# Gather issue on the GpSimd queue: limit on outstanding indirect DMAs

A Trainium2 kernel in raw Bass, reviewed for correctness before it was run.

## The reference

~~~python
import numpy as np
import jax
import jax.numpy as jnp
def _softmax(x, axis=-1):
    return jax.nn.softmax(x, axis=axis)
def _gelu(x):
    return jax.nn.gelu(x, approximate=True)
def _silu(x):
    return jax.nn.silu(x)
def _sigmoid(x):
    return jax.nn.sigmoid(x)
def _layernorm(x, axis=-1, eps=1e-05):
    m = jnp.mean(x, axis=axis, keepdims=True)
    v = jnp.var(x, axis=axis, keepdims=True)
    return (x - m) / jnp.sqrt(v + eps)
def _scatter_add(tgt, idx, src, axis=0):
    return tgt.at[idx].add(src)
def _segment_sum(src, seg, n):
    return jax.ops.segment_sum(src, seg, n)
kernel_name = 'mk_dlrm_tower_d1_rec_r8_516cde'
def setup_inputs(seed: int=0):
    np.random.seed(seed)
    _w = jnp.asarray
    def _rec_inputs():
        import jax
        import jax.numpy as jnp
        _tk = jax.random.key(seed)
        dense_ctx = jax.random.normal(jax.random.fold_in(_tk, 190), (512, 16), jnp.float32)
        ids = jnp.stack([jax.random.randint(jax.random.fold_in(_tk, 200 + f), (512,), 0, v, jnp.int32) for f, v in enumerate([1000, 1000, 1250, 1000, 1000, 125000, 12500, 1000, 12500, 125000, 125000, 12500, 1000, 1000, 1250, 1250, 12500, 1000, 12500, 12500, 1250, 1000, 1000, 1000, 12500, 1250, 1000, 1250, 1000, 1000, 1000, 1000, 1000, 1000, 1250, 1250, 1000, 1000, 12500, 1000])], axis=1)
        tbl_0 = 0.05 * jax.random.normal(jax.random.fold_in(_tk, 500 + 0), (1000, 64), jnp.float32)
        tbl_1 = 0.05 * jax.random.normal(jax.random.fold_in(_tk, 500 + 1), (1000, 64), jnp.float32)
        tbl_2 = 0.05 * jax.random.normal(jax.random.fold_in(_tk, 500 + 2), (1250, 64), jnp.float32)
        tbl_3 = 0.05 * jax.random.normal(jax.random.fold_in(_tk, 500 + 3), (1000, 64), jnp.float32)
        tbl_4 = 0.05 * jax.random.normal(jax.random.fold_in(_tk, 500 + 4), (1000, 64), jnp.float32)
        tbl_5 = 0.05 * jax.random.normal(jax.random.fold_in(_tk, 500 + 5), (125000, 64), jnp.float32)
        tbl_6 = 0.05 * jax.random.normal(jax.random.fold_in(_tk, 500 + 6), (12500, 64), jnp.float32)
        tbl_7 = 0.05 * jax.random.normal(jax.random.fold_in(_tk, 500 + 7), (1000, 64), jnp.float32)
        tbl_8 = 0.05 * jax.random.normal(jax.random.fold_in(_tk, 500 + 8), (12500, 64), jnp.float32)
        tbl_9 = 0.05 * jax.random.normal(jax.random.fold_in(_tk, 500 + 9), (125000, 64), jnp.float32)
        tbl_10 = 0.05 * jax.random.normal(jax.random.fold_in(_tk, 500 + 10), (125000, 64), jnp.float32)
        tbl_11 = 0.05 * jax.random.normal(jax.random.fold_in(_tk, 500 + 11), (12500, 64), jnp.float32)
        tbl_12 = 0.05 * jax.random.normal(jax.random.fold_in(_tk, 500 + 12), (1000, 64), jnp.float32)
        tbl_13 = 0.05 * jax.random.normal(jax.random.fold_in(_tk, 500 + 13), (1000, 64), jnp.float32)
        tbl_14 = 0.05 * jax.random.normal(jax.random.fold_in(_tk, 500 + 14), (1250, 64), jnp.float32)
        tbl_15 = 0.05 * jax.random.normal(jax.random.fold_in(_tk, 500 + 15), (1250, 64), jnp.float32)
        tbl_16 = 0.05 * jax.random.normal(jax.random.fold_in(_tk, 500 + 16), (12500, 64), jnp.float32)
        tbl_17 = 0.05 * jax.random.normal(jax.random.fold_in(_tk, 500 + 17), (1000, 64), jnp.float32)
        tbl_18 = 0.05 * jax.random.normal(jax.random.fold_in(_tk, 500 + 18), (12500, 64), jnp.float32)
        tbl_19 = 0.05 * jax.random.normal(jax.random.fold_in(_tk, 500 + 19), (12500, 64), jnp.float32)
        tbl_20 = 0.05 * jax.random.normal(jax.random.fold_in(_tk, 500 + 20), (1250, 64), jnp.float32)
        tbl_21 = 0.05 * jax.random.normal(jax.random.fold_in(_tk, 500 + 21), (1000, 64), jnp.float32)
        tbl_22 = 0.05 * jax.random.normal(jax.random.fold_in(_tk, 500 + 22), (1000, 64), jnp.float32)
        tbl_23 = 0.05 * jax.random.normal(jax.random.fold_in(_tk, 500 + 23), (1000, 64), jnp.float32)
        tbl_24 = 0.05 * jax.random.normal(jax.random.fold_in(_tk, 500 + 24), (12500, 64), jnp.float32)
        tbl_25 = 0.05 * jax.random.normal(jax.random.fold_in(_tk, 500 + 25), (1250, 64), jnp.float32)
        tbl_26 = 0.05 * jax.random.normal(jax.random.fold_in(_tk, 500 + 26), (1000, 64), jnp.float32)
        tbl_27 = 0.05 * jax.random.normal(jax.random.fold_in(_tk, 500 + 27), (1250, 64), jnp.float32)
        tbl_28 = 0.05 * jax.random.normal(jax.random.fold_in(_tk, 500 + 28), (1000, 64), jnp.float32)
        tbl_29 = 0.05 * jax.random.normal(jax.random.fold_in(_tk, 500 + 29), (1000, 64), jnp.float32)
        tbl_30 = 0.05 * jax.random.normal(jax.random.fold_in(_tk, 500 + 30), (1000, 64), jnp.float32)
        tbl_31 = 0.05 * jax.random.normal(jax.random.fold_in(_tk, 500 + 31), (1000, 64), jnp.float32)
        tbl_32 = 0.05 * jax.random.normal(jax.random.fold_in(_tk, 500 + 32), (1000, 64), jnp.float32)
        tbl_33 = 0.05 * jax.random.normal(jax.random.fold_in(_tk, 500 + 33), (1000, 64), jnp.float32)
        tbl_34 = 0.05 * jax.random.normal(jax.random.fold_in(_tk, 500 + 34), (1250, 64), jnp.float32)
        tbl_35 = 0.05 * jax.random.normal(jax.random.fold_in(_tk, 500 + 35), (1250, 64), jnp.float32)
        tbl_36 = 0.05 * jax.random.normal(jax.random.fold_in(_tk, 500 + 36), (1000, 64), jnp.float32)
        tbl_37 = 0.05 * jax.random.normal(jax.random.fold_in(_tk, 500 + 37), (1000, 64), jnp.float32)
        tbl_38 = 0.05 * jax.random.normal(jax.random.fold_in(_tk, 500 + 38), (12500, 64), jnp.float32)
        tbl_39 = 0.05 * jax.random.normal(jax.random.fold_in(_tk, 500 + 39), (1000, 64), jnp.float32)
        _rk = jax.random.fold_in(_tk, 7)
        W_top1 = 0.0354441 * jax.random.normal(jax.random.fold_in(_tk, 801), (796, 512), jnp.float32)
        W_top2 = 0.0441942 * jax.random.normal(jax.random.fold_in(_tk, 802), (512, 256), jnp.float32)
        W_top3 = 0.0625 * jax.random.normal(jax.random.fold_in(_tk, 803), (256, 1), jnp.float32)
        b_top1 = jnp.zeros((512,), jnp.float32)
        b_top2 = jnp.zeros((256,), jnp.float32)
        return (dense_ctx, ids, tbl_0, tbl_1, tbl_2, tbl_3, tbl_4, tbl_5, tbl_6, tbl_7, tbl_8, tbl_9, tbl_10, tbl_11, tbl_12, tbl_13, tbl_14, tbl_15, tbl_16, tbl_17, tbl_18, tbl_19, tbl_20, tbl_21, tbl_22, tbl_23, tbl_24, tbl_25, tbl_26, tbl_27, tbl_28, tbl_29, tbl_30, tbl_31, tbl_32, tbl_33, tbl_34, tbl_35, tbl_36, tbl_37, tbl_38, tbl_39, W_top1, b_top1, W_top2, b_top2, W_top3)
    dense_ctx, ids, tbl_0, tbl_1, tbl_2, tbl_3, tbl_4, tbl_5, tbl_6, tbl_7, tbl_8, tbl_9, tbl_10, tbl_11, tbl_12, tbl_13, tbl_14, tbl_15, tbl_16, tbl_17, tbl_18, tbl_19, tbl_20, tbl_21, tbl_22, tbl_23, tbl_24, tbl_25, tbl_26, tbl_27, tbl_28, tbl_29, tbl_30, tbl_31, tbl_32, tbl_33, tbl_34, tbl_35, tbl_36, tbl_37, tbl_38, tbl_39, W_top1, b_top1, W_top2, b_top2, W_top3 = _rec_inputs()
    def _L0_rec_setup():
        import jax, jax.numpy as jnp
        import numpy as np
        def _pair_indices(num_fields):
            i_idx, j_idx = np.triu_indices(num_fields, k=1)
            return (jnp.asarray(i_idx), jnp.asarray(j_idx))
        key = jax.random.key(seed)
        k1, k2 = jax.random.split(key)
        B, F, D = (256, 40, 64)
        P = F * (F - 1) // 2
        x = jax.random.normal(k1, (B, F, D), dtype=jnp.float32)
        W = jax.random.normal(k2, (P, D, D), dtype=jnp.float32) * (1.0 / np.sqrt(D))
        return {'x': x, 'W': W}
    _L0_rec_all = _L0_rec_setup()
    _L0_rec_in = {k: v for k, v in _L0_rec_all.items() if k in ('W',)}
    del _L0_rec_all
    return {'dense_ctx': dense_ctx, 'ids': ids, 'tbl_0': tbl_0, 'tbl_1': tbl_1, 'tbl_2': tbl_2, 'tbl_3': tbl_3, 'tbl_4': tbl_4, 'tbl_5': tbl_5, 'tbl_6': tbl_6, 'tbl_7': tbl_7, 'tbl_8': tbl_8, 'tbl_9': tbl_9, 'tbl_10': tbl_10, 'tbl_11': tbl_11, 'tbl_12': tbl_12, 'tbl_13': tbl_13, 'tbl_14': tbl_14, 'tbl_15': tbl_15, 'tbl_16': tbl_16, 'tbl_17': tbl_17, 'tbl_18': tbl_18, 'tbl_19': tbl_19, 'tbl_20': tbl_20, 'tbl_21': tbl_21, 'tbl_22': tbl_22, 'tbl_23': tbl_23, 'tbl_24': tbl_24, 'tbl_25': tbl_25, 'tbl_26': tbl_26, 'tbl_27': tbl_27, 'tbl_28': tbl_28, 'tbl_29': tbl_29, 'tbl_30': tbl_30, 'tbl_31': tbl_31, 'tbl_32': tbl_32, 'tbl_33': tbl_33, 'tbl_34': tbl_34, 'tbl_35': tbl_35, 'tbl_36': tbl_36, 'tbl_37': tbl_37, 'tbl_38': tbl_38, 'tbl_39': tbl_39, 'W_top1': W_top1, 'b_top1': b_top1, 'W_top2': W_top2, 'b_top2': b_top2, 'W_top3': W_top3, 'L0_rec_W': _L0_rec_in['W']}
def reference(dense_ctx, ids, tbl_0, tbl_1, tbl_2, tbl_3, tbl_4, tbl_5, tbl_6, tbl_7, tbl_8, tbl_9, tbl_10, tbl_11, tbl_12, tbl_13, tbl_14, tbl_15, tbl_16, tbl_17, tbl_18, tbl_19, tbl_20, tbl_21, tbl_22, tbl_23, tbl_24, tbl_25, tbl_26, tbl_27, tbl_28, tbl_29, tbl_30, tbl_31, tbl_32, tbl_33, tbl_34, tbl_35, tbl_36, tbl_37, tbl_38, tbl_39, W_top1, b_top1, W_top2, b_top2, W_top3, L0_rec_W):
    import jax
    import jax.numpy as jnp
    def _L0_rec_ref(x, W):
        import jax, jax.numpy as jnp
        import numpy as np
        def _pair_indices(num_fields):
            i_idx, j_idx = np.triu_indices(num_fields, k=1)
            return (jnp.asarray(i_idx), jnp.asarray(j_idx))
        B, F, D = x.shape
        i_idx, j_idx = _pair_indices(F)
        vi = x[:, i_idx, :]
        vj = x[:, j_idx, :]
        viW = jnp.einsum('bpd,pde->bpe', vi, W)
        out = jnp.einsum('bpe,bpe->bp', viW, vj)
        return out
    e = jnp.stack([tbl_0[ids[:, 0]], tbl_1[ids[:, 1]], tbl_2[ids[:, 2]], tbl_3[ids[:, 3]], tbl_4[ids[:, 4]], tbl_5[ids[:, 5]], tbl_6[ids[:, 6]], tbl_7[ids[:, 7]], tbl_8[ids[:, 8]], tbl_9[ids[:, 9]], tbl_10[ids[:, 10]], tbl_11[ids[:, 11]], tbl_12[ids[:, 12]], tbl_13[ids[:, 13]], tbl_14[ids[:, 14]], tbl_15[ids[:, 15]], tbl_16[ids[:, 16]], tbl_17[ids[:, 17]], tbl_18[ids[:, 18]], tbl_19[ids[:, 19]], tbl_20[ids[:, 20]], tbl_21[ids[:, 21]], tbl_22[ids[:, 22]], tbl_23[ids[:, 23]], tbl_24[ids[:, 24]], tbl_25[ids[:, 25]], tbl_26[ids[:, 26]], tbl_27[ids[:, 27]], tbl_28[ids[:, 28]], tbl_29[ids[:, 29]], tbl_30[ids[:, 30]], tbl_31[ids[:, 31]], tbl_32[ids[:, 32]], tbl_33[ids[:, 33]], tbl_34[ids[:, 34]], tbl_35[ids[:, 35]], tbl_36[ids[:, 36]], tbl_37[ids[:, 37]], tbl_38[ids[:, 38]], tbl_39[ids[:, 39]]], axis=1)
    z = _L0_rec_ref(e, L0_rec_W)
    z = z.reshape(z.shape[0], -1)
    h = jnp.concatenate([z, dense_ctx], axis=1)
    h = jnp.maximum(h @ W_top1 + b_top1, 0.0)
    h = jnp.maximum(h @ W_top2 + b_top2, 0.0)
    y = h @ W_top3
    return y
_drawn_inputs = setup_inputs
def setup_inputs(seed=0):
    import zlib
    import numpy as np
    out = dict(_drawn_inputs(seed))
    spreads = {'b_top1': (0.0, 0.1), 'b_top2': (0.0, 0.1)}
    factors = {}
    for name, (base, spread) in spreads.items():
        noise = np.random.default_rng([zlib.crc32(name.encode()), seed]).standard_normal(out[name].shape)
        drawn = base * np.exp(spread * noise) if base else spread * noise
        out[name] = jnp.asarray(drawn.astype(out[name].dtype))
    for name, factor in factors.items():
        out[name] = (out[name] * factor).astype(out[name].dtype)
    return out
~~~

## The kernel before

This version passed the check below.

~~~python
from contextlib import ExitStack
import numpy as np
import concourse.bass as bass
from concourse import mybir
ALU = mybir.AluOpType
ACT = mybir.ActivationFunctionType
F32 = mybir.dt.float32
F32R = mybir.dt.float32r
I32 = mybir.dt.int32
P = 128
B = 512
BT = B // P
F = 40
D = 64
NP = F // 2
N_DENSE = 16
N1, N2 = 512, 256
M1, M2 = N1 // P, N2 // P
ONE_HOT_PAIRS = (0, 2)
ONE_HOT_FIELDS = (0, 1, 3, 4)
TABLE_ROWS = 1000
TK = 8
CHUNK = 8
W_SLOTS = 6
Y_SLOTS = 3
G_UNITS = 12
ROW_SLOTS = 6
ROUND = 4
BANK_ROUNDS = 8
SUM_LAG = 3
MIX_SLOTS = 2
LEADS = {2: 0, 3: 1, 4: 1, 5: 1, 6: 2}
LEAD = 3
PARTIAL_PAIRS = 2
PARTIAL_EVERY = 6
def plan_order():
    one_hot, others = list(ONE_HOT_FIELDS), [f for f in range(F) if f not in ONE_HOT_FIELDS]
    return [(one_hot if p // 2 in ONE_HOT_PAIRS else others).pop(0) for p in range(F)]
ORDER = plan_order()
GATHERED = [k for k in range(NP) if k not in ONE_HOT_PAIRS]
LOOKED_UP = [2 * k + h for k in ONE_HOT_PAIRS for h in range(2)]
def plan_units():
    units, first = [], {}
    for k in range(1, NP):
        first[k] = len(units)
        cross = [("cross", m, k) for m in range(k)]
        if k % 4 == 3:
            cross.insert(min(k, 6), ("inner", k // 4))
        units += cross
    return units, first
UNITS, FIRST = plan_units()
STEPS = len(UNITS)
CHUNKS = -(-STEPS // CHUNK)
ROUNDS = -(-STEPS // ROUND)
BANKS = -(-ROUNDS // BANK_ROUNDS)
LAST_UNITS = STEPS - ROUND * BANK_ROUNDS * (BANKS - 1)
assert LAST_UNITS <= ROUND and STEPS == 195
FIRST_LATE = 2 * PARTIAL_PAIRS
DENSE_ROW = 4
INNER_AT = {u[1]: s for s, u in enumerate(UNITS) if u[0] == "inner"}
def pairs_of(s):
    unit = UNITS[s]
    if unit[0] == "cross":
        _, m, k = unit
        return [(h, h, hh, 2 * m + h, 2 * k + hh) for h in range(2) for hh in range(2)]
    a = 4 * unit[1]
    return [(1 - n % 2, n // 2, n % 2, 2 * (a + n) + 1 - n % 2, 2 * (a + n) + n % 2) for n in range(4)]
def w_columns(s, bank, half):
    at = bank if UNITS[s][0] == "inner" else half
    return slice(D * at, D * at + D)
def z_row(s, bank, half):
    r = s // ROUND
    return r // BANK_ROUNDS, 32 * (s % ROUND) + 4 * (r % BANK_ROUNDS) + 2 * bank + half
def plan_jobs():
    jobs_at = [[] for _ in range(STEPS)]
    jobs_at[0] = [("look", 0), ("look", 1), ("turn", 1)]
    for k in range(2, NP):
        at = FIRST[k] - LEADS.get(k, LEAD)
        jobs_at[at] += [("look", 2 * k), ("look", 2 * k + 1)] if k in ONE_HOT_PAIRS else [("turn", k)]
    for q, s in INNER_AT.items():
        jobs_at[max(FIRST[4 * q + 3], s - 4)].append(("mix", q))
    for pair in range(PARTIAL_PAIRS):
        start = ROUND * BANK_ROUNDS * 2 * (pair + 1) + SUM_LAG + 4
        for m in range(M1):
            jobs_at[start + PARTIAL_EVERY * m].append(("partial", pair, m))
    return jobs_at
JOBS_AT = plan_jobs()
JOBS = [job for at in JOBS_AT for job in at]
TURNS = [job for job in JOBS if job[0] in ("look", "turn", "partial")]
TURN_SEQ = {job: n for n, job in enumerate(TURNS)}
EARLY_TURNS = sum(job[0] != "mix" for job in JOBS_AT[0])
TURN_BANK = [2 * Y_SLOTS - n if n < EARLY_TURNS else 2 * Y_SLOTS for n in range(len(TURNS))]
ON_DVE = [job[0] == "look" or (job[0] == "partial" and job[1] > 0) for job in TURNS]
LOOKS = [job[1] for job in TURNS if job[0] == "look"]
assert LOOKS == LOOKED_UP
def round_at(s):
    r, rest = divmod(s - SUM_LAG - (ROUND - 1), ROUND)
    return r if rest == 0 and r >= 0 else None
def dlrm_tower(nc, ids, ids_one_hot, row_numbers, small_tables, tables, dense_t, w_units, w1, b1, w2, b2, w3, out):
    ctx = ExitStack()
    with ctx:
        def sb(name, shape, dt=F32):
            return ctx.enter_context(nc.sbuf_tensor(name, shape, dt))
        def ps(name, shape):
            return ctx.enter_context(nc.psum_tensor(name, shape, F32))
        def sem(name):
            return ctx.enter_context(nc.semaphore(name))
        ids_sb = sb("ids_sb", [P, BT, F], I32)
        ident = sb("ident", [P, P])
        selector = sb("selector", [P, 62])
        rows = sb("rows", [P, ROW_SLOTS, BT, 2 * D])
        x = sb("x", [P, NP, B])
        numbers = sb("numbers", [P, TK])
        ids_all = sb("ids_all", [P, 2, B], I32)
        table = sb("table", [P, 2, TK * D])
        table_parts = sb("table_parts", [P, 2, TK, 2 * D], F32R)
        w_sb = sb("w_sb", [P, W_SLOTS, CHUNK * P])
        prod = sb("prod", [P, 2 * G_UNITS, B])
        z_sb = sb("z_sb", [P, BANKS, B])
        w3_sb = sb("w3_sb", [P, M2])
        b1_sb = sb("b1_sb", [P, M1])
        b2_sb = sb("b2_sb", [P, M2])
        with nc.sbuf_tensor("one_hot", [P, 2, TK, B], F32R) as one_hot:
            pass
        w1_sb = sb("w1_sb", [P, BANKS, N1])
        w2_sb = sb("w2_sb", [P, M1, N2])
        partial_sb = sb("partial_sb", [P, M1 - 1, B])
        x_mix = sb("x_mix", [P, MIX_SLOTS, 2, B])
        partial = [partial_sb[:, m, :] for m in range(M1 - 1)] + [z_sb[:, 0, :]]
        h1_sb = prod[:, 0:M1, :]
        h2_sb = prod[:, M1:M1 + M2, :]
        y_sb = prod[0:1, M1 + M2, :]
        y_ps = ps("y_ps", [P, Y_SLOTS, 2, B])
        z_ps = ps("z_ps", [P, B])
        t_ps = ps("t_ps", [P, B])[:]
        def turn_ps(n):
            bank = TURN_BANK[n]
            return t_ps if bank == 2 * Y_SLOTS else y_ps[:, bank // 2, bank % 2, :]
        h1_ps = [y_ps[:, m // 2, m % 2, :] for m in range(M1)]
        h2_ps = [y_ps[:, 2, m, :] for m in range(M2)]
        out_ps = t_ps[0:1, :]
        ids_loaded = sem("ids_loaded")
        gathered = [sem(f"gathered{s}") for s in range(ROW_SLOTS)]
        w_loaded = [sem(f"w_loaded{s}") for s in range(W_SLOTS)]
        table_loaded = [sem(f"table_loaded{s}") for s in range(2)]
        numbers_loaded = sem("numbers_loaded")
        w1_loaded = sem("w1_loaded")
        mlp_loaded = sem("mlp_loaded")
        dense_loaded = sem("dense_loaded")
        ident_zeroed = sem("ident_zeroed")
        ident_ready = sem("ident_ready")
        selector_zeroed = sem("selector_zeroed")
        selector_ready = sem("selector_ready")
        z_zeroed = sem("z_zeroed")
        table_high = sem("table_high")
        one_hot_made = sem("one_hot_made")
        turned = sem("turned")
        high_copied = sem("high_copied")
        turn_on_act = sem("turn_on_act")
        turn_on_dve = sem("turn_on_dve")
        mixed = sem("mixed")
        y_ready = sem("y_ready")
        prod_ready = sem("prod_ready")
        round_summed = sem("round_summed")
        z_saved = sem("z_saved")
        h1_summed = sem("h1_summed")
        h1_added = sem("h1_added")
        h1_ready = sem("h1_ready")
        h2_summed = sem("h2_summed")
        h2_ready = sem("h2_ready")
        out_summed = sem("out_summed")
        out_ready = sem("out_ready")
        out_stored = sem("out_stored")
        def wait_turn_done(eng, n):
            if ON_DVE[n]:
                eng.wait_ge(turn_on_dve, sum(ON_DVE[:n + 1]))
            else:
                eng.wait_ge(turn_on_act, n + 1 - sum(ON_DVE[:n + 1]))
        def wait_x(eng, k):
            if k in ONE_HOT_PAIRS:
                wait_turn_done(eng, TURN_SEQ["look", 2 * k + 1])
            else:
                wait_turn_done(eng, TURN_SEQ["turn", k])
        block = ctx.enter_context(nc.Block())
        @block.sync
        def _(sp):
            def load_weights(c):
                if c >= W_SLOTS:
                    sp.wait_ge(y_ready, CHUNK * (c - W_SLOTS + 1))
                sp.dma_start(w_sb[:, c % W_SLOTS, :], w_units[c]).then_inc(w_loaded[c % W_SLOTS], 16)
            def load_table(n):
                if n >= 2:
                    sp.wait_ge(one_hot_made, 2 * (n - 1))
                sp.dma_start(ids_all[:, n % 2, :],
                             ids_one_hot[n:n + 1, :].to_broadcast([P, B])).then_inc(table_loaded[n % 2], 16)
                sp.dma_start(table[:, n % 2, :], small_tables[n]).then_inc(table_loaded[n % 2], 16)
            sp.dma_start(ids_sb[:], ids.rearrange("(t p) f -> p t f", p=P)).then_inc(ids_loaded, 16)
            sp.dma_start(numbers[:], row_numbers).then_inc(numbers_loaded, 16)
            load_table(0)
            load_table(1)
            load_weights(0)
            load_table(2)
            load_table(3)
            for c in range(1, CHUNKS):
                load_weights(c)
                if c == 5:
                    sp.wait_ge(z_zeroed, 1)
                    sp.dma_start(z_sb[DENSE_ROW:DENSE_ROW + N_DENSE, BANKS - 1, :],
                                 dense_t).then_inc(dense_loaded, 16)
                if c == 6:
                    sp.dma_start(w1_sb[:], w1).then_inc(w1_loaded, 16)
                if c == 8:
                    sp.dma_start(w2_sb[:], w2).then_inc(mlp_loaded, 16)
                    sp.dma_start(w3_sb[:], w3).then_inc(mlp_loaded, 16)
                    sp.dma_start(b1_sb[:], b1).then_inc(mlp_loaded, 16)
                    sp.dma_start(b2_sb[:], b2).then_inc(mlp_loaded, 16)
            sp.wait_ge(out_ready, 1)
            sp.dma_start(out.rearrange("b o -> o b"), y_sb).then_inc(out_stored, 16)
            sp.wait_ge(out_stored, 16)
        @block.gpsimd
        def _(pool):
            pool.memset(ident[:], 0.0).then_inc(ident_zeroed, 1)
            pool.wait_ge(ident_zeroed, 1)
            pool.affine_select(out=ident[:], in_=ident[:], compare_op=ALU.not_equal, fill=1.0, base=0,
                               pattern=[[-1, P]], channel_multiplier=1).then_inc(ident_ready, 1)
            pool.wait_ge(ids_loaded, 16)
            for n, k in enumerate(GATHERED):
                if n >= ROW_SLOTS:
                    pool.wait_ge(turned, TURN_SEQ["turn", GATHERED[n - ROW_SLOTS]] + 1)
                for h in range(2):
                    f = ORDER[2 * k + h]
                    for bt in range(BT):
                        pool.indirect_dma_start(
                            rows[:, n % ROW_SLOTS, bt, h * D:(h + 1) * D], None, tables[f],
                            bass.IndirectOffsetOnAxis(ap=ids_sb[:, bt, f:f + 1], axis=0),
                        ).then_inc(gathered[n % ROW_SLOTS], 16)
        @block.scalar
        def _(act):
            def high_table(n):
                act.wait_ge(table_loaded[n % 2], 32 * (n // 2 + 1))
                if n >= 2:
                    act.wait_ge(turned, TURN_SEQ["look", LOOKS[n - 2]] + 1)
                own = D * (n % 2)
                act.activation(table_parts[:, n % 2, :, own:own + D],
                               table[:, n % 2, :].rearrange("p (k d) -> p k d", d=D),
                               ACT.Copy).then_inc(table_high, 1)
            def copy_turn(job):
                n = TURN_SEQ[job]
                if job[0] == "partial" and job[1]:
                    return
                act.wait_ge(turned, n + 1)
                if job[0] == "look":
                    k, h = divmod(job[1], 2)
                    own = slice(D * h, D * h + D)
                    act.activation(x[own, k, :], turn_ps(n)[own, :], ACT.Copy).then_inc(high_copied, 1)
                elif job[0] == "turn":
                    act.activation(x[:, job[1], :], turn_ps(n), ACT.Copy).then_inc(turn_on_act, 1)
                else:
                    act.activation(partial[job[2]], turn_ps(n), ACT.Copy).then_inc(turn_on_act, 1)
            def mix(q):
                if q >= MIX_SLOTS:
                    act.wait_ge(prod_ready, INNER_AT[q - MIX_SLOTS] + 1)
                for n in range(4):
                    k, own = 4 * q + n, slice(D * (n % 2), D * (n % 2) + D)
                    wait_x(act, k)
                    act.activation(x_mix[own, q % MIX_SLOTS, n // 2, :], x[own, k, :],
                                   ACT.Copy).then_inc(mixed, 1)
            def save_bank(r):
                act.wait_ge(round_summed, r + 1)
                act.activation(z_sb[:, r // BANK_ROUNDS, :], z_ps[:], ACT.Copy).then_inc(z_saved, 1)
            high_table(0)
            high_table(1)
            for s in range(STEPS):
                for job in JOBS_AT[s]:
                    if job[0] == "mix":
                        mix(job[1])
                    else:
                        copy_turn(job)
                        if job[0] == "look" and LOOKS.index(job[1]) + 2 < len(LOOKS):
                            high_table(LOOKS.index(job[1]) + 2)
                if (r := round_at(s)) is not None and r % BANK_ROUNDS == BANK_ROUNDS - 1:
                    save_bank(r)
            for r in range(BANK_ROUNDS - 1, ROUNDS, BANK_ROUNDS):
                if ROUND * r + ROUND - 1 + SUM_LAG >= STEPS:
                    save_bank(r)
            act.wait_ge(round_summed, ROUNDS)
            act.wait_ge(dense_loaded, 16)
            for c in range(LAST_UNITS):
                act.activation(z_sb[32 * c:32 * c + 4, BANKS - 1, :], z_ps[32 * c:32 * c + 4, :],
                               ACT.Copy).then_inc(z_saved, 1)
            act.wait_ge(mlp_loaded, 64)
            for m in range(M1):
                act.wait_ge(h1_added, m + 1)
                act.activation(h1_sb[:, m, :], partial[m], ACT.Relu, bias=b1_sb[:, m:m + 1]).then_inc(h1_ready, 1)
            for m in range(M2):
                act.wait_ge(h2_summed, m + 1)
                act.activation(h2_sb[:, m, :], h2_ps[m], ACT.Relu, bias=b2_sb[:, m:m + 1]).then_inc(h2_ready, 1)
            act.wait_ge(out_summed, 1)
            act.activation(y_sb, out_ps, ACT.Copy).then_inc(out_ready, 1)
        @block.vector
        def _(dve):
            dve.memset(selector[:], 0.0).then_inc(selector_zeroed, 1)
            dve.memset(z_sb[:, BANKS - 1, :], 0.0).then_inc(z_zeroed, 1)
            dve.wait_ge(selector_zeroed, 1)
            for n in range(2):
                dve.memset(selector[D * n:D * n + D, 30 + n:31 + n], 1.0).then_inc(selector_ready, 1)
            def compare_ids(n):
                own, other = D * (n % 2), D * (1 - n % 2)
                dve.wait_ge(table_high, n + 1)
                dve.tensor_tensor(table_parts[:, n % 2, :, other:other + D],
                                  table[:, n % 2, :].rearrange("p (k d) -> p k d", d=D),
                                  table_parts[:, n % 2, :, own:own + D].bitcast(F32), ALU.subtract)
                if n == 0:
                    dve.wait_ge(numbers_loaded, 16)
                for k in range(TK):
                    ins = dve.tensor_scalar(one_hot[:, n % 2, k, :], ids_all[:, n % 2, :],
                                            numbers[:, k:k + 1], None, ALU.is_equal)
                    if k % (TK // 2) == TK // 2 - 1:
                        ins.then_inc(one_hot_made, 1)
            def fold(p):
                k, h = divmod(p, 2)
                own, other = slice(D * h, D * h + D), slice(D - D * h, P - D * h)
                dve.wait_ge(high_copied, LOOKS.index(p) + 1)
                dve.tensor_tensor(x[own, k, :], turn_ps(TURN_SEQ["look", p])[other, :], x[own, k, :],
                                  ALU.add).then_inc(turn_on_dve, 1)
            def add_partial(job):
                n = TURN_SEQ[job]
                dve.wait_ge(turned, n + 1)
                dve.tensor_tensor(partial[job[2]], turn_ps(n), partial[job[2]], ALU.add).then_inc(turn_on_dve, 1)
            def multiply(s):
                if s >= G_UNITS:
                    dve.wait_ge(round_summed, (s - G_UNITS) // ROUND + 1)
                unit = UNITS[s]
                if unit[0] == "cross":
                    if unit[1] == 0:
                        wait_x(dve, unit[2])
                    leaf = x[:, unit[2]:unit[2] + 1, :].to_broadcast([P, 2, B])
                else:
                    dve.wait_ge(mixed, 4 * unit[1] + 4)
                    leaf = x_mix[:, unit[1] % MIX_SLOTS, :, :]
                at = 2 * (s % G_UNITS)
                dve.wait_ge(y_ready, s + 1)
                dve.tensor_tensor(prod[:, at:at + 2, :], y_ps[:, s % Y_SLOTS], leaf, ALU.mult).then_inc(prod_ready, 1)
            compare_ids(0)
            compare_ids(1)
            for s in range(STEPS):
                for job in JOBS_AT[s]:
                    if job[0] == "look":
                        fold(job[1])
                        if LOOKS.index(job[1]) + 2 < len(LOOKS):
                            compare_ids(LOOKS.index(job[1]) + 2)
                    elif job[0] == "partial" and job[1]:
                        add_partial(job)
                multiply(s)
            for m in range(M1):
                dve.wait_ge(h1_summed, m + 1)
                dve.tensor_tensor(partial[m], h1_ps[m], partial[m], ALU.add).then_inc(h1_added, 1)
        @block.tensor
        def _(pe):
            def look_up(p, dst):
                n = LOOKS.index(p)
                for k in range(TK):
                    if k % (TK // 2) == 0:
                        pe.wait_ge(one_hot_made, 2 * n + 1 + k // (TK // 2))
                    ins = pe.matmul(dst, table_parts[:, n % 2, k, :], one_hot[:, n % 2, k, :],
                                    start=(k == 0), stop=(k == TK - 1))
                ins.then_inc(turned, 1)
            def turn(job):
                n = TURN_SEQ[job]
                dst = turn_ps(n)
                if TURN_BANK[n] in TURN_BANK[:n]:
                    wait_turn_done(pe, max(i for i in range(n) if TURN_BANK[i] == TURN_BANK[n]))
                if job[0] == "look":
                    look_up(job[1], dst)
                elif job[0] == "turn":
                    at = GATHERED.index(job[1])
                    pe.wait_ge(gathered[at % ROW_SLOTS], 16 * 2 * BT * (at // ROW_SLOTS + 1))
                    for bt in range(BT):
                        ins = pe.transpose(dst[:, P * bt:P * bt + P], rows[:, at % ROW_SLOTS, bt, :], ident[:])
                    ins.then_inc(turned, 1)
                else:
                    _, pair, m = job
                    if m == 0:
                        if pair == 0:
                            pe.wait_ge(w1_loaded, 16)
                        pe.wait_ge(z_saved, 2 * pair + 2)
                    for b in (2 * pair, 2 * pair + 1):
                        ins = pe.matmul(dst, w1_sb[:, b, P * m:P * m + P], z_sb[:, b, :],
                                        start=(b % 2 == 0), stop=(b % 2 == 1))
                    ins.then_inc(turned, 1)
            def multiply(s):
                unit, c = UNITS[s], s // CHUNK
                if s % CHUNK == 0:
                    pe.wait_ge(w_loaded[c % W_SLOTS], 16 * (c // W_SLOTS + 1))
                if s >= Y_SLOTS:
                    pe.wait_ge(prod_ready, s - Y_SLOTS + 1)
                elif any(bank // 2 == s for bank in TURN_BANK[:EARLY_TURNS]):
                    wait_turn_done(pe, max(n for n in range(EARLY_TURNS) if TURN_BANK[n] // 2 == s))
                at, slot = P * (s % CHUNK), s % Y_SLOTS
                low, high = slice(0, D), slice(D, P)
                if unit[0] == "cross":
                    _, m, k = unit
                    if m == 0:
                        wait_x(pe, k)
                    if k == 1:
                        wait_x(pe, 0)
                    for h, own in enumerate((low, high)):
                        ins = pe.matmul(y_ps[:, slot, h, :], w_sb[own, c % W_SLOTS, at:at + P], x[own, m, :],
                                        start=True, stop=True)
                    ins.then_inc(y_ready, 1)
                    return
                for own, into, first in ((low, high, 1), (high, low, 0)):
                    for bank in range(2):
                        k = 4 * unit[1] + 2 * bank + first
                        ins = pe.matmul(y_ps[into, slot, bank, :],
                                        w_sb[own, c % W_SLOTS, at + D * bank:at + D * bank + D], x[own, k, :],
                                        start=True, stop=True)
                ins.then_inc(y_ready, 1)
            def sum_round(r):
                units = range(ROUND * r, min(ROUND * r + ROUND, STEPS))
                pe.wait_ge(prod_ready, units[-1] + 1)
                if r == 0:
                    pe.wait_ge(selector_ready, 2)
                elif r % BANK_ROUNDS == 0:
                    pe.wait_ge(z_saved, r // BANK_ROUNDS)
                row = 4 * (r % BANK_ROUNDS)
                for n in range(2):
                    for u in units:
                        last = n == 1 and (r % BANK_ROUNDS == BANK_ROUNDS - 1 or u + ROUND >= STEPS)
                        q = 32 * (u % ROUND)
                        ins = pe.matmul(z_ps[q:q + 32, :], selector[:, 30 - row - 2 * n:62 - row - 2 * n],
                                        prod[:, 2 * (u % G_UNITS) + n, :],
                                        start=(n == 0 and row == 0), stop=last)
                ins.then_inc(round_summed, 1)
            def first_layer(b, m):
                if m == 0:
                    pe.wait_ge(z_saved, b + 1 if b < BANKS - 1 else b + LAST_UNITS)
                return pe.matmul(h1_ps[m], w1_sb[:, b, P * m:P * m + P], z_sb[:, b, :],
                                 start=(b == FIRST_LATE), stop=(b == BANKS - 1))
            pe.wait_ge(ident_ready, 1)
            for s in range(STEPS):
                for job in JOBS_AT[s]:
                    if job[0] != "mix":
                        turn(job)
                multiply(s)
                if (r := round_at(s)) is not None:
                    sum_round(r)
            for r in range(ROUNDS - 1):
                if ROUND * r + ROUND - 1 + SUM_LAG >= STEPS:
                    sum_round(r)
            assert STEPS % Y_SLOTS == 0
            pe.wait_ge(prod_ready, STEPS - 2)
            for m in range(2):
                first_layer(FIRST_LATE, m)
            sum_round(ROUNDS - 1)
            pe.wait_ge(prod_ready, STEPS)
            for b in range(FIRST_LATE, BANKS):
                for m in range(2 if b == FIRST_LATE else 0, M1):
                    ins = first_layer(b, m)
                    if b == BANKS - 1:
                        ins.then_inc(h1_summed, 1)
            pe.wait_ge(mlp_loaded, 64)
            for k in range(M1):
                pe.wait_ge(h1_ready, k + 1)
                for m in range(M2):
                    ins = pe.matmul(h2_ps[m], w2_sb[:, k, P * m:P * m + P], h1_sb[:, k, :],
                                    start=(k == 0), stop=(k == M1 - 1))
                    if k == M1 - 1:
                        ins.then_inc(h2_summed, 1)
            for k in range(M2):
                pe.wait_ge(h2_ready, k + 1)
                ins = pe.matmul(out_ps, w3_sb[:, k:k + 1], h2_sb[:, k, :], start=(k == 0), stop=(k == M2 - 1))
            ins.then_inc(out_summed, 1)
def pair_numbers():
    return {p: n for n, p in enumerate(zip(*np.triu_indices(F, k=1)))}
def lay_out_units(w):
    number = pair_numbers()
    laid = np.zeros((CHUNKS, P, CHUNK, P), w.dtype)
    for s in range(STEPS):
        for rows, bank, half, i, j in pairs_of(s):
            i, j = ORDER[i], ORDER[j]
            m = w[number[(i, j)]] if i < j else w[number[(j, i)]].T
            laid[s // CHUNK, D * rows:D * rows + D, s % CHUNK, w_columns(s, bank, half)] = m
    return laid.reshape(CHUNKS, P, CHUNK * P)
def lay_out_top1(w):
    number = pair_numbers()
    laid = np.zeros((P, BANKS, N1), w.dtype)
    for s in range(STEPS):
        for _, bank, half, i, j in pairs_of(s):
            z_bank, row = z_row(s, bank, half)
            i, j = ORDER[i], ORDER[j]
            laid[row, z_bank] = w[number[(min(i, j), max(i, j))]]
    laid[DENSE_ROW:DENSE_ROW + N_DENSE, BANKS - 1] = w[len(number):]
    return laid
def lay_out_table(t):
    laid = np.zeros((P * TK, D), t.dtype)
    laid[:TABLE_ROWS] = t
    return laid.reshape(P, TK * D)
def kernel(**inputs):
    import concourse.bacc as _bacc
    from concourse.bass_utils import run_bass_kernel_spmd as _run
    a = {name: np.ascontiguousarray(x) for name, x in inputs.items()}
    gathered = [f for f in range(F) if f not in ONE_HOT_FIELDS]
    arrays = {
        "in_ids": a["ids"],
        "in_ids_one_hot": np.ascontiguousarray(a["ids"][:, ONE_HOT_FIELDS].T),
        "in_row_numbers": np.arange(P * TK, dtype=np.float32).reshape(P, TK),
        "in_small_tables": np.stack([lay_out_table(a[f"tbl_{f}"]) for f in ONE_HOT_FIELDS]),
        **{f"in_tbl_{f}": a[f"tbl_{f}"] for f in gathered},
        "in_dense_t": np.ascontiguousarray(a["dense_ctx"].T),
        "in_w_units": lay_out_units(a["L0_rec_W"]),
        "in_w1": lay_out_top1(a["W_top1"]),
        "in_b1": np.ascontiguousarray(a["b_top1"].reshape(M1, P).T),
        "in_w2": np.ascontiguousarray(a["W_top2"].reshape(M1, P, N2).transpose(1, 0, 2)),
        "in_b2": np.ascontiguousarray(a["b_top2"].reshape(M2, P).T),
        "in_w3": np.ascontiguousarray(a["W_top3"].reshape(M2, P).T),
    }
    nc = _bacc.Bacc("TRN2", target_bir_lowering=False, num_devices=1)
    ap = {name: nc.dram_tensor(name, x.shape, mybir.dt.from_np(x.dtype), kind="ExternalInput").ap()
          for name, x in arrays.items()}
    out = nc.dram_tensor("out_y", (B, 1), F32, kind="ExternalOutput").ap()
    dlrm_tower(nc, ap["in_ids"], ap["in_ids_one_hot"], ap["in_row_numbers"], ap["in_small_tables"],
               {f: ap[f"in_tbl_{f}"] for f in gathered}, ap["in_dense_t"], ap["in_w_units"],
               ap["in_w1"], ap["in_b1"], ap["in_w2"], ap["in_b2"], ap["in_w3"], out)
    r = _run(nc, [arrays], core_ids=[0])
    return r.results[0]["out_y"]
~~~

## The change

The change bounds how many embedding-row gathers the GpSimd queue keeps outstanding. Before issuing indirect DMA number i, the queue waits until DMA number i minus `IN_FLIGHT` (3) has landed. It reads that from the per-slot `gathered` semaphores the tensor engine already uses, so no new semaphore or buffer is needed. The order of gathers, the row slots and every consumer stay as they were.

~~~diff
--- before.py
+++ after.py
@@ -32,8 +32,9 @@
 LEADS = {2: 0, 3: 1, 4: 1, 5: 1, 6: 2}
 LEAD = 3
 PARTIAL_PAIRS = 2
 PARTIAL_EVERY = 6
+IN_FLIGHT = 3
 def plan_order():
     one_hot, others = list(ONE_HOT_FIELDS), [f for f in range(F) if f not in ONE_HOT_FIELDS]
     return [(one_hot if p // 2 in ONE_HOT_PAIRS else others).pop(0) for p in range(F)]
 ORDER = plan_order()
@@ -229,8 +230,12 @@
                     pool.wait_ge(turned, TURN_SEQ["turn", GATHERED[n - ROW_SLOTS]] + 1)
                 for h in range(2):
                     f = ORDER[2 * k + h]
                     for bt in range(BT):
+                        if (landed := 2 * BT * n + BT * h + bt - IN_FLIGHT) >= 0:
+                            before, its = divmod(landed, 2 * BT)
+                            pool.wait_ge(gathered[before % ROW_SLOTS],
+                                         16 * (2 * BT * (before // ROW_SLOTS) + its + 1))
                         pool.indirect_dma_start(
                             rows[:, n % ROW_SLOTS, bt, h * D:(h + 1) * D], None, tables[f],
                             bass.IndirectOffsetOnAxis(ap=ids_sb[:, bt, f:f + 1], axis=0),
                         ).then_inc(gathered[n % ROW_SLOTS], 16)
~~~

## The check

The check is the build for the chip, then a run in the instruction-level simulator with its race detector on. The run must end, and the outputs must be finite and agree with the reference within bounds. The ways it can end:

A. it passes
B. a data race: two accesses to the same memory (SBUF, PSUM or DRAM) that nothing orders, a PSUM bank conflict among them
C. a semaphore race: a wait that different increments can meet, or an increment or clear that is not ordered with a wait and can change what the wait sees
D. deadlock or hang: instructions wait on each other for ever, whether the build finds the cycle, the simulator stops, or the run times out
E. NaN or inf turns up in an output or on the way
F. wrong values: finite, but they differ from the reference by more than the check allows
G. a read of memory that was never written or still holds another tile's data, or an access out of bounds
H. the build refuses the kernel: no space, an operand or instruction that the hardware rules do not allow, or a check of the builder such as low-precision accumulation
I. the chip stops the program with an error

## The review, before the run

Only the GpSimd stream changes. It gains waits and loses none, so every ordering edge of the earlier version remains.

**Indices.** `landed = 2 * BT * n + BT * h + bt - IN_FLIGHT` is the flat DMA number minus 3, with eight DMAs per pair. `divmod(landed, 2 * BT)` gives the pair position and the index inside it. The target `16 * (2 * BT * (before // ROW_SLOTS) + its + 1)` is the count after `its + 1` DMAs of that use of the slot. Pair 6, first DMA: landed = 45, before = 5, its = 5, target 96 on `gathered[5]`. That is arithmetically right.

**Deadlock.** Each new wait names DMAs already issued by the same queue. The largest target on a slot never exceeds 16 times the DMAs issued on it. Of the gathers, the older wait on `turned` needs none later than those of pair n-6, whose eight DMAs were all issued earlier. No cycle appears. Safe.

**Row buffers.** `rows[:, n % ROW_SLOTS, bt, ...]` is written by the gathers and read by `pe.transpose`. The read is ordered by `pe.wait_ge(gathered[at % ROW_SLOTS], 16 * 2 * BT * (at // ROW_SLOTS + 1))`, that is 128, 256 or 384. Each value needs all eight DMAs of that use. The next use waits for `turned`, so nothing later can fill the count early. Safe, unchanged.

**Other buffers.** PSUM banks, the `one_hot` space reused by `w1_sb`, `w2_sb`, `partial_sb` and `x_mix`, the weight slots and `z_sb` are untouched. Their guards do not depend on gather timing. Shapes, dtypes and numerics are identical, and no read of unwritten memory is added.

**The new waits on `gathered`.** This place deserves the least trust. All eight DMAs of a pair add 16 to one semaphore, and up to three are outstanding at each wait.

- First new wait: n=0, h=0, bt=3. DMAs 0, 1 and 2 are issued, all on `gathered[0]`, which can reach 48. The wait is for 16 and is meant to mean "DMA 0 landed". DMA 1 or DMA 2 alone supplies 16, and so do partial counts from all three.
- Next: the target is 32, meant for DMAs 0 and 1. DMA 2 or DMA 3 can stand in for either.
- At a pair's end with its=5, DMAs 5, 6 and 7 may all be outstanding. The target is 96 of a possible 128. With its=6 the target is 112 of 128.
- Only its=7 asks for the full 128 and is unambiguous.

There are 144 DMAs and 141 new waits. Seventeen of them have its=7, so 124 can be met by different sets of increments.

Nothing in the code orders these increments. Issue order on one queue does not help: the Trainium skill's DMA page says two DMAs on the same queue are not ordered in completion. It also says that when two in-flight DMAs share a semaphore, a later one's early engine completions can fill an earlier one's count. Its remedy is one semaphore per in-flight transfer.

The rest of the kernel avoids the problem: its waits on DMA semaphores ask for the full sum of what is in flight there. `table_loaded` is waited at 32 and then 64, 32 for each table's two DMAs, `mlp_loaded` at 64 for its four, and each `w_loaded` slot holds one DMA at a time. Before this change, `gathered` was waited only at full groups.

No data depends on the early release: the wait is only a throttle and the transposes still wait for the whole group. So wrong values or a data race should not follow. A detector that checks whether a wait has one definite set of satisfying increments should still object, already at the fourth gather. The way to a pass is a detector that treats completions on one GpSimd DMA queue as in order.

Chances: A 27%, B 3%, C 64%, D 2%, E 0.5%, F 1%, G 0.5%, H 1.5%, I 0.5%.

Forecast: C

## The result

The version failed with a semaphore race.

~~~text
SemaphoreRace: Pool (I-137) waits for semaphore $101 gathered0 >= 16, which can be met by Pool (I-128) (incremented it to 16) and also by Pool (I-134) (incremented it to 48): on hardware the wait may pass after either.
~~~

## The repair

A later version passed the same check. Against the failing version:

~~~diff
--- before.py
+++ after.py
@@ -141,7 +141,7 @@
         h2_ps = [y_ps[:, 2, m, :] for m in range(M2)]
         out_ps = t_ps[0:1, :]
         ids_loaded = sem("ids_loaded")
-        gathered = [sem(f"gathered{s}") for s in range(ROW_SLOTS)]
+        gathered = [sem(f"gathered{i}") for i in range(2 * BT)]
         w_loaded = [sem(f"w_loaded{s}") for s in range(W_SLOTS)]
         table_loaded = [sem(f"table_loaded{s}") for s in range(2)]
         numbers_loaded = sem("numbers_loaded")
@@ -232,13 +232,11 @@
                     f = ORDER[2 * k + h]
                     for bt in range(BT):
                         if (landed := 2 * BT * n + BT * h + bt - IN_FLIGHT) >= 0:
-                            before, its = divmod(landed, 2 * BT)
-                            pool.wait_ge(gathered[before % ROW_SLOTS],
-                                         16 * (2 * BT * (before // ROW_SLOTS) + its + 1))
+                            pool.wait_ge(gathered[landed % (2 * BT)], 16 * (landed // (2 * BT) + 1))
                         pool.indirect_dma_start(
                             rows[:, n % ROW_SLOTS, bt, h * D:(h + 1) * D], None, tables[f],
                             bass.IndirectOffsetOnAxis(ap=ids_sb[:, bt, f:f + 1], axis=0),
-                        ).then_inc(gathered[n % ROW_SLOTS], 16)
+                        ).then_inc(gathered[BT * h + bt], 16)
         @block.scalar
         def _(act):
             def high_table(n):
@@ -379,7 +377,8 @@
                     look_up(job[1], dst)
                 elif job[0] == "turn":
                     at = GATHERED.index(job[1])
-                    pe.wait_ge(gathered[at % ROW_SLOTS], 16 * 2 * BT * (at // ROW_SLOTS + 1))
+                    for i in range(2 * BT - IN_FLIGHT, 2 * BT):
+                        pe.wait_ge(gathered[i], 16 * (at + 1))
                     for bt in range(BT):
                         ins = pe.transpose(dst[:, P * bt:P * bt + P], rows[:, at % ROW_SLOTS, bt, :], ident[:])
                     ins.then_inc(turned, 1)
~~~

## Which parts matter

Each of these was run through the same check:

- only the part of the repair at lines 235 to 237 (from `before, its = divmod(landed, 2 * BT)`) of the failing version: was refused by the build ("IndexError: list index out of range /   line 525, in kernel: dlrm_tower(nc, ap["in_ids"], ap["in_ids_one_hot"], ap["in_row_numbers"], ap["in_small_tables"], /   line 221, in dlrm_tower: @block.gpsimd")
- only the part of the repair at lines 241 to 241 (from `).then_inc(gathered[n % ROW_SLOTS], 16)`) of the failing version: was refused by the build ("IndexError: list index out of range /   line 527, in kernel: dlrm_tower(nc, ap["in_ids"], ap["in_ids_one_hot"], ap["in_row_numbers"], ap["in_small_tables"], /   line 221, in dlrm_tower: @block.gpsimd")
- only the part of the repair at lines 382 to 382 (from `pe.wait_ge(gathered[at % ROW_SLOTS], 16 * 2 * BT * (at // ROW_SLOTS + `) of the failing version: was refused by the build ("IndexError: list index out of range /   line 528, in kernel: dlrm_tower(nc, ap["in_ids"], ap["in_ids_one_hot"], ap["in_row_numbers"], ap["in_small_tables"], /   line 363, in dlrm_tower: @block.tensor")
- the repair without its part at lines 144 to 144 (from `gathered = [sem(f"gathered{s}") for s in range(ROW_SLOTS)]`) of the failing version: was refused by the build ("IndexError: list index out of range /   line 526, in kernel: dlrm_tower(nc, ap["in_ids"], ap["in_ids_one_hot"], ap["in_row_numbers"], ap["in_small_tables"], /   line 221, in dlrm_tower: @block.gpsimd")
- the repair without its part at lines 235 to 237 (from `before, its = divmod(landed, 2 * BT)`) of the failing version: deadlocked ("DeadlockException: Deadlock detected! / simulate(): machine quiescent with 17 timeline(s) still parked — deadlock: /   core 0 I-141: parked on SemWait { wait: SyncWait { sync_type: semaphore, id: 101, ant_name: Some("gathered0"), wait_mode: sem_ge_imm, wait_value: Some(32), wait_reg: None }, receive_overhead_ns: 8 }")
- the repair without its part at lines 382 to 382 (from `pe.wait_ge(gathered[at % ROW_SLOTS], 16 * 2 * BT * (at // ROW_SLOTS + `) of the failing version: deadlocked ("DeadlockException: Deadlock detected! / simulate(): machine quiescent with 25 timeline(s) still parked — deadlock: /   core 0 I-1543: parked on DeviceAcquire { device: Engine { engine: PE, component: WAIT_STAGE }, role: OTHER, parts: DeviceParts { mask: 65535, mode: 0 } }")

## Why

**The fault.** The change adds a wait in the GpSimd loop that reads a shared count as if it named one DMA:

`pool.wait_ge(gathered[before % ROW_SLOTS], 16 * (2 * BT * (before // ROW_SLOTS) + its + 1))`

All eight gathers of a pair increment the same semaphore through `.then_inc(gathered[n % ROW_SLOTS], 16)`. With `IN_FLIGHT = 3`, the wait sits before the fourth gather (n=0, h=0, bt=3). There landed = 3 - 3 = 0, so before = 0, its = 0, and the wait is `gathered0 >= 16`. Only landed = 0 gives that semaphore and that target, so this is the wait in the message.

Three gathers precede it in the queue, all on `gathered0`, and no wait separates them. They take the semaphore to 16, 32 and 48. The fourth gather stands behind the wait, so the increments to 16 and 48 named in the message belong to these three. The wait is meant to say that the first gather landed, but nothing orders the three completions. The count can reach 16 without the first.

The same holds for every target below a full group. Of the 141 new waits, 17 ask for all eight DMAs of a pair and are exact, and 124 are ambiguous. The run reported only the first.

**What removes it.** The repair gives each position in a pair its own semaphore: eight in `gathered = [sem(f"gathered{i}") for i in range(2 * BT)]`, incremented by `gathered[BT * h + bt]`. Gather i waits on `gathered[landed % (2 * BT)]`. Two gathers on one semaphore are eight apart, and the earlier is waited for before gather i-5 is issued. So at most one is in flight per semaphore, and 16 * (landed // 8 + 1) names exactly one DMA. This is a cure: the wait now means what it says.

The tensor engine must follow the new layout. It waits only on positions 5, 6 and 7. That suffices because the queue waited for position 4 before it issued position 7, and for 0 to 3 before that.

**The partial runs.** They show that the changed lines belong together.

- Any of the three changed uses alone, or the repair without the longer list, indexes up to 7 in a list of six and ends in `IndexError`.
- Without the new Pool wait, the old formula asks `gathered0` for 32 at landed = 1, before the fifth gather. Only the first gather has added to it. The next contributor is the ninth gather, later in the same queue behind that wait, so it never comes. The message shows this value.
- Without the new tensor wait, the first `("turn", 1)` asks `gathered0` for 128 and stands before the transposes that increment `turned`. In the Pool loop, the wait on `turned` stands before the first gather of the seventh pair. Six pairs leave `gathered0` at 96, so each waits for the other. The message names only a PE wait stage; this cycle is read from the code.

No run left out the changed increment alone. The version before the change, which had no limit, passed, so dropping the limit also clears the check.

**Not settled.** The message does not show why the checker names the increment to 48 and not the one to 32. No run shows that the limit of three is useful.

## On a chip

The wait can pass early on a chip too: the Trainium skill's DMA page says DMAs on one queue are not ordered in completion and that DMAs in flight on one semaphore can fill each other's counts. By the code the harm is confined to an inexact limit, since the transposes still wait for the full 128, 256 or 384 and row-slot reuse still waits on `turned`. Nothing shown was run on a chip.

## The review in hindsight

The review forecast C and named the exact wait. The deciding step was "First new wait: n=0, h=0, bt=3. DMAs 0, 1 and 2 are issued, all on `gathered[0]`, which can reach 48. The wait is for 16". The message shows the same semaphore, target and final count.

It got there by counting which increments could be outstanding at the wait, and it noted that the earlier version waited on `gathered` only at full groups. It also kept the consequence apart from the fault: the transposes still need the whole group, so it gave wrong values and a data race little chance.

The 27% on a pass rested on one open point, whether the detector takes completions on one GpSimd queue as ordered. The run shows that it does not for these gathers. The remedy it cited, one semaphore per in-flight transfer, is what the repair does within a window of eight. One count is loose: "up to three are outstanding at each wait" holds only if the waits are exact, and since partial counts can meet them, four gathers can be outstanding at the second new wait. The verdict does not rest on it.

## What to carry to other kernels

When a wait is added on a semaphore that several DMAs in flight share, list every increment that could be outstanding there; if no wait separates those DMAs, a target below their full sum does not say which DMA landed, even on one queue. A limit on outstanding DMAs can rotate semaphores so that each has at most one DMA in flight; check that this holds at every wait. When increments move to other semaphores, move every wait with them and recount: here, leaving either the Pool wait or the tensor wait on the old formula deadlocked.
